# A change to a kernel

A Trainium2 kernel in raw Bass for eight cores. Each change is traced through the code before it is run; then its result is given, and at the end why.

## The inputs

From the reference program:

~~~python
kernel_name = 'mk_flamingo_gated_d2_seqx_r4_2a418d'
~~~

The reference program's inputs, by name, type and shape, before any split over the cores:

~~~text
x: float32 [8, 100, 256]
ctx_768: float32 [8, 361, 192]
mask_BxS2_bk0: bool [8, 361]
g_xattn: float32 [2]
g_ffn: float32 [2]
L0_xattn_Wq: float32 [256, 512]
L0_xattn_Wk: float32 [192, 512]
L0_xattn_Wv: float32 [192, 512]
L0_xattn_Wo: float32 [512, 256]
L0_xattn_bo: float32 [256]
L0_ffn_wf: float32 [256, 256]
L0_ffn_uf: float32 [256, 256]
L0_ffn_bf: float32 [256]
L0_ffn_wi: float32 [256, 256]
L0_ffn_ui: float32 [256, 256]
L0_ffn_bi: float32 [256]
L0_ffn_wc: float32 [256, 256]
L0_ffn_uc: float32 [256, 256]
L0_ffn_bc: float32 [256]
L0_ffn_wo: float32 [256, 256]
L0_ffn_uo: float32 [256, 256]
L0_ffn_bo: float32 [256]
L0_ffn_in_c: float32 [256]
L1_xattn_ln_x_g: float32 [192]
L1_xattn_ln_x_b: float32 [192]
L1_xattn_ln_l_g: float32 [256]
L1_xattn_ln_l_b: float32 [256]
L1_xattn_qn_g: float32 [64]
L1_xattn_kn_g: float32 [64]
L1_xattn_Wq: float32 [256, 256]
L1_xattn_Wkv: float32 [512, 192]
L1_xattn_Wlkv: float32 [512, 256]
L1_xattn_Wo: float32 [256, 256]
L1_xattn_bo: float32 [256]
L1_ffn_router_w: float32 [32, 256]
L1_ffn_router_bias: float32 [32]
L1_ffn_gate_w: float32 [32, 128, 256]
L1_ffn_up_w: float32 [32, 128, 256]
L1_ffn_down_w: float32 [32, 256, 128]
L1_ffn_sgate_w: float32 [512, 256]
L1_ffn_sup_w: float32 [512, 256]
L1_ffn_sdown_w: float32 [256, 512]
~~~

## The kernel

This version passes the check below. Parts that the changes do not touch are left out, as marked.

~~~python
import concourse.bass as bass
from concourse import mybir
from contextlib import ExitStack
NCORES = 8
NB = 8
S = 100
D = 256
KD = D // 128
C = 192
CR = C - 128
L = 361
LE = L + 1
LT = 3
LP = LT * 128
LR = L - 2 * 128
H0 = 8
H1 = 4
DH = 64
I0 = H0 * DH
I1 = H1 * DH
NK1 = LP + S
NE = 32
NSH = 4
GROUP = 4
NGROUPS = (NSH + NE) // GROUP
PART = GROUP * D
EARLY_GROUPS = 2
BIG = 1e30
HEADS0 = NB * H0
# ... lines 30 to 32 left out
class Jobs:
# ... lines 34 to 48 left out
    def bank(self, key):
        return self.banks[self.at[key]]
    def done(self, key):
        return self.at[key] + 1
# ... lines 53 to 58 left out
def build(nc, x, consts_in, ctx, ctx_t, mask, rows, w0, wo0, wffn, wlat, wctx, wo1, wrt, wmoe, ident_in, out):
    F = mybir.dt.float32
# ... lines 61 to 64 left out
    AX = mybir.AxisListType
    with ExitStack() as stack, ExitStack() as early, ExitStack() as late:
        def sb(name, shape, dt=F, where=stack):
            return where.enter_context(nc.sbuf_tensor(name, shape, dt))
# ... lines 69 to 74 left out
        gains = sb("gains", [128, 4])
        half_bias = sb("half_bias", [128, 4])
        qk_gain = sb("qk_gain", [128, 1])
# ... lines 78 to 81 left out
        onesb = sb("onesb", [1, S], BF16)
        mask8 = sb("mask8", [1, L], mybir.dt.uint8)
        maskb = sb("maskb", [1, NK1], BF16)
        bob = sb("bob", [S, 2, D])
        X = sb("X", [S, NB, D])
        Xo = sb("Xo", [S, D])
# ... lines 88 to 94 left out
        nmax = sb("nmax", [S, HEADS0 + H1])
        esum = sb("esum", [S, HEADS0 + H1])
# ... lines 97 to 109 left out
        Wlat = sb("Wlat", [128, KD, 3 * I1])
        Wctx = sb("Wctx", [128, 2, 2 * I1])
        Wo1 = sb("Wo1", [128, KD, D])
        Wrt = sb("Wrt", [128, KD, NE])
        kT1 = sb("kT1", [128, KD, NK1])
        V1 = sb("V1", [128, LT + 1, I1])
# ... lines 116 to 121 left out
        def chunks(ap, k):
            return ap.rearrange("p (k n) -> p k n", k=k)
        w_raw = [sb(f"w_raw{i}", [128, 3 * PART]) for i in range(EARLY_GROUPS)]
# ... lines 125 to 131 left out
        cval = in_slot1(LT * C, 2 * LP, 2)
        kraw = in_slot1(LT * C + 2 * LP, LT * I1, LT)
        ksq = in_slot1(LT * C + 2 * LP + LT * I1, LT * I1, LT)
# ... lines 135 to 149 left out
        zN = sb("zN", [S, D], F, late)
        zT = sb("zT", [128, KD, S], F, late)
        sqs = osb[:, 1, :]
        ssq = sb("ssq", [S, 2 * H1], F, late)
        rq = sb("rq", [S, 2 * H1], F, late)
        qkn = osb[:, 0, :]
        qT1 = sb("qT1", [128, KD, S], F, late)
        P1last = sb("P1last", [S, 512], F, late)
# ... lines 158 to 164 stand in the diff
        prob = sb("prob", [S, NE + 8], F, late)
        rest = sb("rest", [S, NE + 8], F, late)
        top = sb("top", [S, 8], F, late)
        w_tok = sb("w_tok", [S, NE], F, late)
        lmax = sb("lmax", [S, 1], F, late)
        lsum = sb("lsum", [S, 1], F, late)
        lrec = sb("lrec", [S, 1], F, late)
        sil = sb("sil", [128, 2, GROUP * S], F, late)
# ... lines 173 to 180 stand in the diff
                 "plink",
                 "tanh_g", "whi", "zeroed", "biased", "k_split", "q_split", "wv_split", "wo_split", "ct_high", "ct_split",
                 "st0", "rs0", "xn0", "st1", "rs1", "xn1",
                 "j1", "e1a", "e1v", "h1",
# ... lines 185 to 201 stand in the diff
        ld_wq = [sem("ld_wq0"), sem("ld_wq1")]
        ld_we = [sem(f"ld_we{g}") for g in range(NGROUPS)]
        def around0(p, place):
            b, c = divmod(p, H0 // 2)
            n = b + 1
            first = [[("v", b, 2)], [("xt", n), ("wo", b - 1)], [("v", n, 0), ("x1", b - 1)], [("k", n, 1)]]
            if b % 2 == 0:
                second = [[("k", b, 2), ("q", b, 1)], [("k", b, 3), ("gc", b - 2)], [("k", n, 0), ("gf", b - 1)]]
            else:
                second = [[("k", b, 2), ("gc", b - 2)], [("k", b, 3), ("k", n, 0)], [("q", n, 0), ("gf", b - 1)]]
            second.append([("v", n, 1), ("gi", b - 1), ("ot", b)])
            keys = [key for key in (second if place else first)[c] if 0 <= key[1] < NB and (key[0] not in ("xt", "q") or key[1] % 2 == 0)]
            if place == 1 and c < LT and b == 3:
                keys.append(("ct", c))
            if place == 1 and b == NB - 1:
                keys += [[("kv", 0)], [("kv", 1), ("kv", 2)], [], []][c]
# ... lines 218 to 224 stand in the diff
            if key[0] in ("wo", "ct"):
                return "dve"
            return "act" if key[0] in ("ot", "x1", "gf", "gi", "gc", "kv", "kt") else "both"
        J1 = Jobs([bank[i] for i in (4, 5, 0, 1, 6)], [bank[1], bank[6], bank[0]], [bank[i] for i in (4, 5, 3)],
                  [(key, left_by(key)) for key in BEFORE0 + FIRST0 + [k for p in range(HEADS0 // 2) for i in range(2) for k in around0(p, i)] + AFTER0])
        SBANK = [bank[2], bank[3]]
# ... lines 231 to 237 stand in the diff
        @block.sync
        def _(sp):
            def load_ct(b):
                s = b % 2
                if b >= 2:
                    sp.wait_ge(ct_split, b - 1)
                sp.dma_start(cT[:, s, :, :], chunks(ctx_t[b], KD)).then_inc(ld_ct[s], 16)
# ... lines 245 to 251 stand in the diff
            load_half(raw_k, 0, 0, ld_wk)
            load_half(raw_q, 2, 0, ld_wq)
            for i in range(2):
                sp.dma_start(raw_v[:, i * HALF:(i + 1) * HALF], w0[1, i]).then_inc(ld_wv, 16)
            load_half(raw_k, 0, 1, ld_wk)
            load_half(raw_q, 2, 1, ld_wq)
            load_ct(1)
            sp.dma_start(consts[:, :], consts_in).then_inc(ld_small, 16)
            sp.dma_start(bob[:, 0, :], rows[0:D].partition_broadcast(S)).then_inc(ld_small, 16)
            sp.dma_start(bob[:, 1, :], rows[2 * D:3 * D].partition_broadcast(S)).then_inc(ld_small, 16)
            sp.dma_start(bo_row[:, :], rows[D:2 * D].partition_broadcast(1)).then_inc(ld_small, 16)
            sp.dma_start(X[:, 2:NB, :], chunks(x[:, 2 * D:NB * D], NB - 2)).then_inc(ld_xrest, 16)
            load_ct(2)
            sp.dma_start(WF[:, :, :, :], wffn.rearrange("p (g k n) -> p g k n", g=8, k=KD)).then_inc(ld_wf, 16)
            sp.wait_ge(k_split, 2)
            sp.dma_start(raw_k, wo0).then_inc(ld_wo, 16)
            sp.dma_start(ctok, chunks(ctx, LT)).then_inc(ld_ctok, 16)
            sp.dma_start(Wctx[:, :, :], chunks(wctx, KD)).then_inc(ld_l1, 16)
            sp.dma_start(Wlat[:, :, :], chunks(wlat, KD)).then_inc(ld_l1, 16)
            sp.dma_start(Wo1[:, :, :], chunks(wo1, KD)).then_inc(ld_l1, 16)
            sp.dma_start(Wrt[:, :, :], chunks(wrt, KD)).then_inc(ld_l1, 16)
            sp.dma_start(mask8[:, :], mask).then_inc(ld_mask, 16)
            sp.wait_ge(q_split, 2)
            sp.wait_ge(wv_split, 1)
            sp.wait_ge(wo_split, 1)
# ... lines 277 to 288 stand in the diff
        @block.gpsimd
        def _(pool):
            chain = [0]
            def own_result(ins):
                chain[0] += 1
                ins.then_inc(plink, 1)
                pool.wait_ge(plink, chain[0])
            def power(dst, src, width):
                return pool.tensor_tensor(dst, src, nhalf[0:dst.shape[0], 0:width], ALU.pow)
            pool.memset(nhalf[:, :], -0.5).then_inc(init, 1)
            pool.memset(unit[:, :], 1.0).then_inc(init, 1)
            pool.memset(onesb[:, :], 1.0).then_inc(init, 1)
            pool.memset(twos[:, :], 2.0).then_inc(init, 1)
            def split_ct1():
# ... lines 303 to 305 left out
                pool.tensor_tensor(cTs[1][:, 1, :, :], cT[:, 1, :, :], cTs[0][:, 1, :, :].bitcast(F), ALU.subtract).then_inc(ct_split, 1)
            pool.wait_ge(init, 4)
            def power0(b):
                pool.wait_ge(st0, b + 1)
                power(RS[:, 0, b:b + 1], MV[:, 0, b, 1:2], 1).then_inc(rs0, 1)
            def power1(b):
                pool.wait_ge(st1, b + 1)
                power(RS[:, 1, b:b + 1], MV[:, 1, b, 1:2], 1).then_inc(rs1, 1)
            def choose(dst, src, b, done):
                width = src.shape[0]
                if b == 0:
                    pool.tensor_scalar(dst, src, ownb[0:width, 0:1], None, ALU.mult).then_inc(done, 1)
                else:
# ... lines 319 to 321 left out
                    part = scratch[0:width, 0:n]
                    if len(src.shape) == 3:
                        part = chunks(part, KD)
                    own_result(pool.tensor_scalar(part, src, ownb[0:width, b:b + 1], None, ALU.mult))
                    pool.wait_ge(done, b)
                    pool.tensor_tensor(dst, dst, part, ALU.add).then_inc(done, 1)
                    pool.wait_ge(done, b + 1)
            def choose_x(b):
                pool.wait_ge(e1v, J1.emptied(("wo", b))[1])
                choose(Xo[:, :], X[:, b, :], b, own_x)
            def choose_t(b):
                pool.wait_ge(e1a, J1.emptied(("x1", b))[1])
# ... lines 334 to 339 left out
            pool.tensor_tensor(W0H[CR:128, 1, 1, :], src[CR:128, 1, :], W0H[CR:128, 1, 1, :].bitcast(F), ALU.subtract).then_inc(wv_split, 1)
            pool.wait_ge(whi, 6)
            pool.wait_ge(q_split, 1)
            pool.tensor_tensor(Wq0L[:, :, 256:512], half_of(raw_q, 1), W0H[:, 2, :, 256:512].bitcast(F), ALU.subtract).then_inc(q_split, 1)
# ... lines 344 to 348 left out
            pool.tensor_tensor(halves[1], wide, halves[0].bitcast(F), ALU.subtract).then_inc(wo_split, 1)
            pool.wait_ge(ld_small, 16 * 4)
            for b in range(NB):
# ... lines 352 to 356 left out
                if b == 1:
                    pool.wait_ge(cst, 1)
                    power(rstdc[:, :], mvc[:, :, 1], LT).then_inc(crs, 1)
# ... lines 360 to 364 left out
                if b == 2:
                    pool.wait_ge(ld_mask, 16)
                    pool.memset(maskb[:, L:LP], -BIG).then_inc(mask_set, 1)
                    pool.memset(maskb[:, LP:NK1], 0.0).then_inc(mask_set, 1)
                    pool.tensor_scalar(maskb[:, 0:L], mask8[:, :], BIG, -BIG, ALU.mult, ALU.add).then_inc(mask_set, 1)
                if b == NB - 1:
                    pool.wait_ge(kss, 1)
                    own_result(power(rk[:, :], ssk[:, :], LT * H1))
                    view = kraw.rearrange("p t (h d) -> p t h d", d=DH)
                    for i in range(LT):
                        pool.tensor_tensor(view[:, i, :, :], view[:, i, :, :],
                                           rk[:, i * H1:(i + 1) * H1].unsqueeze(2).broadcast_to([128, H1, DH]), ALU.mult).then_inc(knd, 1)
            power1(NB - 1)
            choose_x(NB - 1)
# ... lines 379 to 386 stand in the diff
        def _(pe):
            E1 = {"act": e1a, "dve": e1v}
            def empty(key):
                before = J1.before(key)
                if before:
                    pe.wait_ge(E1[before[0]], before[1])
            def emptied(key):
                eng, n = J1.emptied(key)
# ... lines 395 to 424 left out
            def score0(p):
# ... lines 426 to 431 left out
                lo = b % 2 * S
# ... lines 433 to 440 left out
            def turn_rows(dst, src, n):
                for k in range(n):
                    m = pe.transpose(dst[:, k * S:(k + 1) * S], src[:, k * 128:(k + 1) * 128], ident[0:S, 0:S])
                return m
# ... lines 445 to 457 left out
            def gates(dst, b, g):
                if b == NB - 1:
                    return gates_of_x(dst, b, g)
                for i in range(KD):
                    part = dst[:, i * S:(i + 1) * S]
# ... lines 463 to 467 left out
            def beside(key):
# ... lines 469 to 528 left out
                elif name == "gc":
                    m = gates(dst, b, WC_)
                elif name == "ct":
                    pe.wait_ge(cnd, 1)
                    for k, r in ((0, 128), (1, CR)):
                        m = pe.transpose(dst[0:r, k * 128:(k + 1) * 128], ctok[:, b, k * 128:k * 128 + r], ident[:, :])
                elif name == "kv":
                    if b == 0:
# ... lines 537 to 543 stand in the diff
                        m = pe.transpose(dst[:, k * 128:(k + 1) * 128], kraw[:, b, k * 128:(k + 1) * 128], ident[:, :])
                m.then_inc(j1, 1)
            def keep_busy(n):
                for i in range(n):
                    pe.matmul(bank[3][0:S, :], P[:, 0, 0:S], P[:, 1, :], start=True, stop=True)
# ... lines 549 to 569 left out
            def keep_warm(n, free):
                for i in range(n):
                    pe.matmul(free[0:S, :], ident[:, 0:S], WF[:, 0, :, :], start=True, stop=True)
            for key in AFTER0:
                if key == ("x1", NB - 1):
                    pt_wait(HEADS0 - 2)
                    pt_wait(HEADS0 - 1)
                    pe.wait_ge(expd, HEADS0)
                    pe.wait_ge(celld, NB)
                    for last in AFTER0[-3:]:
                        gates_of_cell(last)
                beside(key)
            pe.wait_ge(expd, HEADS0)
            hx = bank[2][0:S, 0:D]
            pe.matmul(hx, twos[:, :], bo_row[:, :], start=True, stop=False)
# ... lines 585 to 625 stand in the diff
                    pe.wait_ge(v_a, 1)
# ... lines 627 to 645 stand in the diff
            pe.wait_ge(yt_v, 1)
            pe.wait_ge(yt_a, 1)
            for k in range(KD):
                m = pe.matmul(bank[2][0:S, 0:NE], yT[:, k, :], Wrt[:, k, :], start=k == 0, stop=k == KD - 1)
            m.then_inc(logd, 1)
            def gate_up(g):
                pe.wait_ge(ld_we[g], 16)
                for p, (dst, ready, left) in enumerate(((GATE[g % 2], gate_d, sild), (UP[g % 2], up_d, hidd))):
                    w = part(g, p)
                    if g >= 2:
                        pe.wait_ge(left, g - 1)
                    for e in range(GROUP):
                        for k in range(KD):
                            at = (k * GROUP + e) * 128
                            m = pe.matmul(dst[:, e * S:(e + 1) * S], w[:, at:at + 128], yT[:, k, :], start=k == 0, stop=k == KD - 1)
                    m.then_inc(ready, 1)
# ... lines 662 to 674 stand in the diff
            gate_up(0)
            gate_up(1)
            for g in range(NGROUPS):
                down(g)
                if g + 2 < NGROUPS:
                    gate_up(g + 2)
        @block.scalar
        def _(act):
            def job(key):
                act.wait_ge(j1, J1.done(key))
            def copy(dst, src, scale=1.0):
                return act.activation(dst, src, ACT.Copy, scale=scale)
# ... lines 687 to 691 left out
            def high_ct(b):
                s = b % 2
                act.wait_ge(ld_ct[s], 16 * (b // 2 + 1))
                act.wait_ge(j1, J1.done(("k", b - 2, H0 // 2 - 1)))
                copy(cTs[0][:, s, :, :], cT[:, s, :, :]).then_inc(ct_high, 1)
            def exps(g):
# ... lines 698 to 700 left out
                act.activation(P[:, g % 3, 0:L], SBANK[g % AHEAD][0:S, 0:L], ACT.Exp, bias=nmax[:, g:g + 1],
                               accum_out=esum[:, g:g + 1]).then_inc(expd, 1)
            def turned(g):
# ... lines 704 to 706 left out
                copy(PTs[:, g % 2, 0:LT * S], bank[4 + g % 2][:, 0:LT * S]).then_inc(pt_a, 1)
            def out_high(b):
                act.wait_ge(normed, b + 1)
                copy(oTh[:, b % 2, :, :], chunks(oT0[:, :], 4)).then_inc(oth, 1)
            def beside(key):
# ... lines 712 to 717 left out
                if name == "xt":
                    copy(xnT0[0][:, :, :], chunks(src[:, 0:4 * S], KD)).then_inc(h1, 1)
                elif name == "x1":
                    if b >= 2:
                        act.wait_ge(own_t, b - 1)
                    copy(xT2[:, s, :, :], chunks(src[:, 0:KD * S], KD), 2.0).then_inc(e1a, 1)
                elif name == "k":
                    if key[2] == 0 and b >= 2:
                        act.wait_ge(scored, H0 * (b - 1))
                    copy(kT0[0][:, s, key[2], :], src[:, 0:LE]).then_inc(h1, 1)
                elif name == "v":
                    if key[2] == 0 and b >= 2:
                        act.wait_ge(pvd, H0 * (b - 1))
                    copy(v0[:, s, key[2], :], src[:, :]).then_inc(e1a, 1)
                elif name == "q":
                    i = key[2] * 2
                    copy(qT0[0][:, b // 2 % 2, i:i + 2, :], chunks(src[:, 0:4 * S], 2), DH ** -0.5).then_inc(h1, 1)
                elif name == "ot":
                    copy(inverse_t[:, :], src[:, 0:4 * S]).then_inc(e1a, 1)
                elif name == "gf":
# ... lines 738 to 741 left out
                    m.then_inc(e1a, 1)
                elif name == "gi":
                    for i in range(KD):
                        m = act.activation(gate_fi[:, KD + i, :], src[:, i * S:(i + 1) * S], ACT.Tanh, bias=half_bias[:, KD + i:KD + i + 1], scale=0.25)
                    m.then_inc(e1a, 1)
                elif name == "gc":
                    for i in range(KD):
                        m = act.activation(gate_c[:, i, :], src[:, i * S:(i + 1) * S], ACT.Tanh, bias=colv[:, BC + i:BC + i + 1], scale=0.5)
# ... lines 750 to 757 stand in the diff
            act.wait_ge(ld_ct[0], 16)
            high(cTs[0][:, 0, :, :], cT[:, 0, :, :])
            high_half(0, raw_k, 0, ld_wk)
            high_half(2, raw_q, 0, ld_wq)
            for key in BEFORE0[1:]:
                if key == ("q", 0, 0):
                    act.wait_ge(ld_wv, 32)
                    high(W0H[:, 1, :, :], chunks(raw_v, KD))
# ... lines 766 to 774 left out
            act.activation(gains[:, :], rowb[:, 0:4], ACT.Tanh).then_inc(tanh_g, 1)
# ... lines 776 to 787 left out
                if c == 2 and b + 2 < NB:
                    high_ct(b + 2)
            out_high(NB - 1)
            for key in AFTER0:
# ... lines 792 to 815 stand in the diff
            act.activation(logit[:, :], logit[:, :], ACT.Exp).then_inc(lexp, 1)
            def gated(g):
                act.wait_ge(gate_d, g + 1)
                if g >= 2:
                    act.wait_ge(hidd, g - 1)
                act.activation(sil[:, g % 2, :], GATE[g % 2][:, 0:GROUP * S], ACT.Silu).then_inc(sild, 1)
            for g in range(NGROUPS):
                gated(g)
        @block.vector
        def _(dve):
            chain = [0]
            def own_result(ins):
                chain[0] += 1
                ins.then_inc(link, 1)
                dve.wait_ge(link, chain[0])
            def job(key):
                dve.wait_ge(j1, J1.done(key))
            def stats(src, p, b, done):
# ... lines 834 to 836 left out
                if p == 2:
                    dve.tensor_scalar(mv[:, 1:2], mv[:, 1:2], 1.0 + 1e-5, 1e-10, ALU.mult, ALU.add).then_inc(done, 1)
                else:
                    dve.tensor_scalar(mv[:, 1:2], mv[:, 1:2], 1e-5, None, ALU.add).then_inc(done, 1)
            def standardise(dst, src, p, b):
                return dve.tensor_scalar(dst, src, MV[:, p, b, 0:1], RS[:, p, b:b + 1], ALU.subtract, ALU.mult)
            def low(key, dst, src, hi):
                dve.wait_ge(h1, J1.high[key])
                return dve.tensor_tensor(dst, src, hi.bitcast(F), ALU.subtract)
            def low_part(dst, src, hi, n, done):
                dve.wait_ge(whi, n)
                dve.tensor_tensor(dst, src, hi.bitcast(F), ALU.subtract).then_inc(done, 1)
            dve.memset(P[:, :, :], 0.0).then_inc(zeroed, 1)
            def low_half_k(i, n):
# ... lines 851 to 854 left out
                dve.tensor_tensor(W0H[CR:128, 0, 1, cols], src[CR:128, 1, :], W0H[CR:128, 0, 1, cols].bitcast(F), ALU.subtract).then_inc(k_split, 1)
# ... lines 856 to 858 left out
            def low_ct(b):
# ... lines 860 to 862 left out
                dve.tensor_tensor(cTs[1][:, s, :, :], cT[:, s, :, :], cTs[0][:, s, :, :].bitcast(F), ALU.subtract).then_inc(ct_split, 1)
# ... lines 864 to 866 left out
            def maximum(g):
                dve.wait_ge(scored, g + 1)
                dve.tensor_reduce(nmax[:, g:g + 1], SBANK[g % AHEAD][0:S, 0:L], AX.X, ALU.max, negate=True).then_inc(maxed, 1)
            def turned(g):
# ... lines 871 to 873 left out
                dve.tensor_copy(PTs[:, g % 2, 0:LT * S], bank[4 + g % 2][:, 0:LT * S]).then_inc(pt_v, 1)
            def sums_inverted(b):
# ... lines 876 to 878 left out
                dve.tensor_copy(inverse[:, :].rearrange("p (h d) -> p h d", d=DH),
                                esum[:, g0:g0 + H0].unsqueeze(2).broadcast_to([S, H0, DH])).then_inc(recd, 1)
            def beside(key):
# ... lines 882 to 886 left out
                if name == "xt":
                    low(key, xnT0[1][:, :, :], chunks(src[:, 0:4 * S], KD), xnT0[0][:, :, :]).then_inc(e1v, 1)
# ... lines 889 to 891 left out
                elif name == "v":
                    job(key)
                    dve.tensor_copy(v0[0:LR, s, LT - 1, :], src[0:LR, :]).then_inc(e1v, 1)
                elif name == "q":
                    i = key[2] * 2
                    dve.wait_ge(h1, J1.high[key])
                    dve.scalar_tensor_tensor(out=qT0[1][:, b // 2 % 2, i:i + 2, :].rearrange("p k n -> p (k n)"), in0=src[:, 0:4 * S],
                                             scalar=DH ** -0.5, in1=qT0[0][:, b // 2 % 2, i:i + 2, :].bitcast(F).rearrange("p k n -> p (k n)"),
                                             op0=ALU.mult, op1=ALU.subtract).then_inc(e1v, 1)
                elif name == "wo":
                    job(key)
                    dve.scalar_tensor_tensor(out=X[:, b, :], in0=src[0:S, 0:D], scalar=gains[0:S, 0:1], in1=X[:, b, :],
                                             op0=ALU.mult, op1=ALU.add).then_inc(e1v, 1)
                    dve.wait_ge(e1v, J1.emptied(key)[1])
# ... lines 906 to 911 left out
            def normalise(b):
                dve.wait_ge(e1a, J1.emptied(("ot", b))[1])
                dve.wait_ge(pvd, (b + 1) * H0)
                dve.tensor_tensor(oT0[:, :], bank[7][:, 0:4 * S], inverse_t[:, :], ALU.mult).then_inc(normed, 1)
            def out_low(b):
                dve.wait_ge(normed, b + 1)
                dve.wait_ge(oth, b + 1)
                dve.tensor_tensor(oTl[:, b % 2, :, :], chunks(oT0[:, :], 4), oTh[:, b % 2, :, :].bitcast(F), ALU.subtract).then_inc(otl, 1)
            def new_cell(t):
                s = t % 2
                dve.wait_ge(e1a, J1.emptied(("gc", t))[1])
# ... lines 923 to 926 left out
                dve.scalar_tensor_tensor(out=cell2[:, 1 - s, :, :], in0=kept[:, :, :], scalar=0.5, in1=entered[:, :, :],
                                         op0=ALU.mult, op1=ALU.add).then_inc(celld, 1)
            def x1_norm(b):
                dve.wait_ge(rs1, b + 1)
                standardise(XN1[:, b % 2, :], X[:, b, :], 1, b).then_inc(xn1, 1)
# ... lines 932 to 934 left out
            for b in range(2):
                dve.wait_ge(rs0, b + 1)
                standardise(XN0[:, b, :], X[:, b, :], 0, b).then_inc(xn0, 1)
# ... lines 938 to 948 left out
            for p in range(HEADS0 // 2):
# ... lines 950 to 971 left out
                if c == 1 and b == 0:
                    dve.wait_ge(tanh_g, 1)
                    dve.tensor_scalar(half_bias[:, :], colv[:, BF:BF + 4], 0.5, None, ALU.mult).then_inc(biased, 1)
                    dve.tensor_scalar(qk_gain[:, :], colv[:, QN_G:QN_G + 1], colv[:, KN_G:KN_G + 1], DH ** -0.5, ALU.mult, ALU.mult)
                    dve.tensor_scalar(cell2[:, 0, :, :], colv[:, IN_C:IN_C + KD].unsqueeze(2).broadcast_to([128, KD, S]), 2.0, None, ALU.mult).then_inc(celld, 1)
# ... lines 977 to 981 left out
                if c == 0 and b == 1:
# ... lines 983 to 989 left out
                    dve.tensor_scalar(mvc[:, :, 1], mvc[:, :, 1], 1e-5, None, ALU.add).then_inc(cst, 1)
# ... lines 991 to 995 left out
                if c == 2 and b == NB - 1:
                    dve.wait_ge(e1a, J1.emptied(("kv", LT - 1))[1])
                    own_result(dve.tensor_reduce(ssk[:, :], ksq.rearrange("p t (h d) -> p t h d", d=DH), AX.X, ALU.add))
                    dve.tensor_scalar(ssk[:, :], ssk[:, :], 1.0 / DH, 1e-16, ALU.mult, ALU.max).then_inc(kss, 1)
# ... lines 1000 to 1003 left out
                if c >= 2 and ahead:
                    n = b + c
                    dve.wait_ge(rs0, n + 1)
                    standardise(XN0[:, n % 2, :], X[:, n, :], 0, n).then_inc(xn0, 1)
# ... lines 1008 to 1021 left out
            dve.wait_ge(thd, 1)
            dve.memset(P1last[:, NK1:512], 0.0)
            own_result(dve.scalar_tensor_tensor(out=Xo[:, :], in0=th[:, :], scalar=gains[0:S, 2:3], in1=Xo[:, :], op0=ALU.mult, op1=ALU.add))
            stats(Xo[:, :], 2, 0, st2)
            dve.wait_ge(rs2, 1)
            standardise(zN[:, :], Xo[:, :], 2, 0).then_inc(z2d, 1)
            dve.wait_ge(z2d, 1)
            own_result(dve.tensor_tensor(Xo[:, :], Xo[:, :], bob[:, 1, :], ALU.add))
# ... lines 1030 to 1060 stand in the diff
            dve.wait_ge(ytd, 1)
            dve.tensor_copy(yT[:, 0, :], YT[0][:, 0:S]).then_inc(yt_v, 1)
            def hidden(g):
# ... lines 1064 to 1078 stand in the diff
            own_result(dve.tensor_tensor(logit[:, :], bank[2][0:S, 0:NE], rowb[0:S, 4:ROWS], ALU.add))
            own_result(dve.tensor_reduce(lmax[:, :], logit[:, :], AX.X, ALU.max))
            dve.tensor_scalar(logit[:, :], logit[:, :], lmax[:, 0:1], None, ALU.subtract).then_inc(lsub, 1)
            own_result(dve.memset(prob[:, NE:NE + 8], -1.0))
            dve.wait_ge(lexp, 1)
            own_result(dve.tensor_reduce(lsum[:, :], logit[:, :], AX.X, ALU.add))
            own_result(dve.reciprocal(lrec[:, :], lsum[:, :]))
            own_result(dve.tensor_scalar(prob[:, 0:NE], logit[:, :], lrec[:, 0:1], None, ALU.mult))
            own_result(dve.max(top[:, :], prob[:, 0:NE]))
            own_result(dve.memset(top[:, 4:8], -1.0))
            own_result(dve.match_replace(rest[:, :], in_to_replace=top[:, :], in_values=prob[:, :], imm_value=0.0))
            own_result(dve.tensor_tensor(logit[:, :], prob[:, 0:NE], rest[:, 0:NE], ALU.subtract))
            own_result(dve.tensor_reduce(lsum[:, :], logit[:, :], AX.X, ALU.add))
            own_result(dve.tensor_scalar(lsum[:, :], lsum[:, :], 1e-12, None, ALU.max))
            own_result(dve.reciprocal(lrec[:, :], lsum[:, :]))
            dve.tensor_scalar(w_tok[:, :], logit[:, :], lrec[:, 0:1], gains[0:S, 3:4], ALU.mult, ALU.mult).then_inc(w_done, 1)
            dve.wait_ge(w_done, 1)
            hidden(0)
# ... lines 1097 to 1106 stand in the diff
    import concourse.bacc as bacc
    from concourse.bass_utils import run_bass_kernel_spmd as run
    a = {k: np.asarray(v) for k, v in inputs.items()}
    def pad(v):
        return np.concatenate([v, np.zeros(128 * KD - v.shape[0], v.dtype)]).reshape(KD, 128)
    def twice(w):
# ... lines 1113 to 1121 stand in the diff
                           pad(a["L0_ffn_bf"]), pad(a["L0_ffn_bi"]), pad(a["L0_ffn_bc"])])
    def by_partition(w):
        return w.reshape(-1, 128, w.shape[1]).transpose(1, 0, 2).reshape(128, -1)
    def halves(w):
        return np.stack([by_partition(w[:, i * 256:(i + 1) * 256]) for i in range(2)])
    def for_all(v):
        return np.repeat(v[None, :], 128, 0)
    shared = {
# ... lines 1130 to 1150 left out
    shared = {"in_" + k: np.ascontiguousarray(v) for k, v in shared.items()}
# ... lines 1152 to 1157 left out
~~~

## The check

Each version is built for the chip and then run in the instruction-level simulator with its race detector on. The run must end, and the outputs must be finite and agree with the reference within bounds. A version can fail by a data race, a semaphore race, a deadlock, NaN or inf, wrong values, a read of memory that it has not written, or a refusal by the build. The simulator fills memory that was never written with NaN and refuses most reads of bytes that still belong to an earlier tile.

## Change 1, to the kernel above

~~~diff
--- before.py
+++ after.py
@@ -158,7 +158,6 @@
         PT1late = sb("PT1late", [128, 2, 4 * S], F, late)
         P1 = [P[:, h, :] for h in range(H1 - 1)] + [P1last[:, :]]
         PT1 = [PTs[:, h, :] for h in range(2)] + [PT1late[:, h, :] for h in range(2)]
-        o1 = sb("o1", [S, I1], F, late)
         o1T = sb("o1T", [128, KD, S], F, late)
         yT = sb("yT", [128, KD, S], F, late)
         logit = sb("logit", [S, NE], F, late)
@@ -173,8 +172,9 @@
         hid = PTs
         late.close()
         bank = [stack.enter_context(nc.psum_tensor(f"bank{i}", [128, 512], F)) for i in range(8)]
+        SLOT = [0] + list(range(2, NGROUPS)) + [1]
         def part(g, p):
-            return w_raw[g][:, p * PART:(p + 1) * PART]
+            return w_raw[SLOT[g]][:, p * PART:(p + 1) * PART]
         names = ["ld_x", "ld_xrest", "ld_small", "ld_wv", "ld_wo", "ld_ctok", "ld_l1", "ld_wf", "ld_mask", "stored",
                  "init",
                  "link",
@@ -185,17 +185,16 @@
                  "scored", "maxed", "expd", "ptd", "pt_a", "pt_v", "pvd", "recd", "normed", "oth", "otl",
                  "celld", "own_x", "own_t",
                  "cst", "crs", "cnd", "kss", "knd", "mask_set",
-                 "hx_done", "thd", "st2", "rs2", "z2d", "ztd", "zt_a", "zt_v", "qkd", "vd", "sqd", "qss", "rqd", "qknd",
-                 "qktd", "qt_v", "kt_a", "v_a", "scored1", "maxed1", "expd1", "ptd1", "pt1_a", "pt1_v", "pvd1", "normed1",
-                 "otd1", "ot_v", "ot_a", "wod1", "st3", "rs3", "y3d", "ytd", "yt_v", "yt_a",
+                 "hx_done", "thd", "st2", "rs2", "z2d", "ztd", "zt_a", "zt_v", "qkd", "vd", "sqd", "qss", "rqd", "qknd", "qtd", "vcd", "vc_a",
+                 "qktd", "qt_a", "kt_a", "v_a", "scored1", "maxed1", "expd1", "ptd1", "pt1_a", "pt1_v", "pvd1", "ot_a", "wod1", "st3", "rs3", "y3d", "ytd", "yt_v", "yt_a",
                  "logd", "lsub", "lexp", "w_done",
                  "gate_d", "up_d", "sild", "hidd", "downd", "summed"]
         sems = {n: sem(n) for n in names}
         (ld_x, ld_xrest, ld_small, ld_wv, ld_wo, ld_ctok, ld_l1, ld_wf, ld_mask, stored, init, link, plink,
          tanh_g, whi, zeroed, biased, k_split, q_split, wv_split, wo_split, ct_high, ct_split, st0, rs0, xn0, st1, rs1, xn1, j1, e1a, e1v, h1,
          scored, maxed, expd, ptd, pt_a, pt_v, pvd, recd, normed, oth, otl, celld, own_x, own_t, cst, crs, cnd, kss, knd, mask_set,
-         hx_done, thd, st2, rs2, z2d, ztd, zt_a, zt_v, qkd, vd, sqd, qss, rqd, qknd, qktd, qt_v, kt_a, v_a,
-         scored1, maxed1, expd1, ptd1, pt1_a, pt1_v, pvd1, normed1, otd1, ot_v, ot_a, wod1, st3, rs3, y3d, ytd, yt_v, yt_a,
+         hx_done, thd, st2, rs2, z2d, ztd, zt_a, zt_v, qkd, vd, sqd, qss, rqd, qknd, qtd, vcd, vc_a, qktd, qt_a, kt_a, v_a,
+         scored1, maxed1, expd1, ptd1, pt1_a, pt1_v, pvd1, ot_a, wod1, st3, rs3, y3d, ytd, yt_v, yt_a,
          logd, lsub, lexp, w_done, gate_d, up_d, sild, hidd, downd, summed) = (sems[n] for n in names)
         ld_ct = [sem("ld_ct0"), sem("ld_ct1")]
         ld_wk = [sem("ld_wk0"), sem("ld_wk1")]
@@ -218,7 +217,7 @@
             return keys
         BEFORE0 = [("xt", 0), ("k", 0, 0), ("q", 0, 0)]
         FIRST0 = [("k", 0, 1), ("v", 0, 0), ("v", 0, 1)]
-        AFTER0 = [("gc", NB - 2), ("wo", NB - 1)] + [("kt", i) for i in range(LT)] + [(n, NB - 1) for n in ("x1", "gf", "gi", "gc")]
+        AFTER0 = [("gc", NB - 2), ("kt", 0), ("kt", 1), ("wo", NB - 1), ("kt", 2)] + [(n, NB - 1) for n in ("x1", "gf", "gi", "gc")]
         def left_by(key):
             if key[0] == "v":
                 return "dve" if key[2] == LT - 1 else "act"
@@ -231,7 +230,8 @@
         AHEAD = len(SBANK)
         SB1 = [bank[2], bank[3], bank[0], bank[1]]
         PB1 = [bank[4], bank[5], bank[6], bank[7]]
-        ZT, OT, YT = [bank[3], bank[0]], [bank[3], bank[4]], [bank[1], bank[3]]
+        ZT, YT = [bank[5], bank[7]], [bank[1], bank[3]]
+        WB1 = [bank[0], bank[1], bank[3], bank[4]]
         GATE, UP, DOWN = [bank[4], bank[5]], [bank[6], bank[7]], [bank[0], bank[1], bank[2], bank[3]]
         SUMS = 1 + NE
         block = stack.enter_context(nc.Block())
@@ -245,7 +245,7 @@
             def load_half(slot, g, i, done):
                 sp.dma_start(slot[:, i * HALF:(i + 1) * HALF], w0[g, i]).then_inc(done[i], 16)
             def load_group(g):
-                sp.dma_start(w_raw[g][:, :], wmoe[g, :, :]).then_inc(ld_we[g], 16)
+                sp.dma_start(w_raw[SLOT[g]][:, :], wmoe[g, :, :]).then_inc(ld_we[g], 16)
             sp.dma_start(X[:, 0:2, :], chunks(x[:, 0:2 * D], 2)).then_inc(ld_x, 16)
             sp.dma_start(ident[:, :], ident_in).then_inc(ld_x, 16)
             load_ct(0)
@@ -277,12 +277,13 @@
             load_group(0)
             for b in range(3, NB):
                 load_ct(b)
-            sp.wait_ge(j1, J1.done(("kt", LT - 1)))
-            load_group(1)
             sp.wait_ge(pvd, HEADS0)
             sp.wait_ge(j1, J1.done(("wo", NB - 1)))
-            for g in range(EARLY_GROUPS, NGROUPS):
+            for g in range(1, NGROUPS - 1):
                 load_group(g)
+            sp.wait_ge(j1, J1.done(("kt", LT - 1)))
+            sp.wait_ge(vcd, LT)
+            load_group(NGROUPS - 1)
             sp.wait_ge(summed, SUMS)
             sp.dma_start(out, Xo[:, :]).then_inc(stored, 16)
             sp.wait_ge(stored, 16)
@@ -379,8 +380,10 @@
             choose_t(NB - 1)
             pool.wait_ge(st2, 1)
             power(RS[:, 2, 0:1], MV[:, 2, 0, 1:2], 1).then_inc(rs2, 1)
-            pool.wait_ge(qss, 1)
-            power(rq[:, :], ssq[:, :], 2 * H1).then_inc(rqd, 1)
+            for i in range(2):
+                part = slice(i * H1, (i + 1) * H1)
+                pool.wait_ge(qss, i + 1)
+                power(rq[:, part], ssq[:, part], H1).then_inc(rqd, 1)
             pool.wait_ge(st3, 1)
             power(RS[:, 3, 0:1], MV[:, 3, 0, 1:2], 1).then_inc(rs3, 1)
         @block.tensor
@@ -537,7 +540,7 @@
                         pe.wait_ge(ld_l1, 64)
                     emptied(("ct", b))
                     for k, r in ((0, 128), (1, CR)):
-                        m = pe.matmul(dst[:, :], cval[0:r, k, b * 128:(b + 1) * 128], Wctx[0:r, k, :], start=k == 0, stop=k == 1)
+                        m = pe.matmul(dst[:, 0:I1], cval[0:r, k, b * 128:(b + 1) * 128], Wctx[0:r, k, 0:I1], start=k == 0, stop=k == 1)
                 elif name == "kt":
                     pe.wait_ge(knd, LT)
                     for k in range(KD):
@@ -585,41 +588,63 @@
             pe.wait_ge(own_t, NB)
             for k in range(KD):
                 pe.matmul(hx, xT2o[:, k, :], WF[:, WO_, k, :], start=False, stop=False)
+            def mask_to(h):
+                pe.matmul(SB1[h][0:S, 0:NK1], onesb[:, :], maskb[:, :], start=True, stop=False)
+            def context_values(i):
+                dst = (bank[6], bank[6], bank[4])[i][:, i % 2 * I1:(i % 2 + 1) * I1]
+                for k, r in ((0, 128), (1, CR)):
+                    m = pe.matmul(dst, cval[0:r, k, i * 128:(i + 1) * 128], Wctx[0:r, k, I1:2 * I1], start=k == 0, stop=k == 1)
+                m.then_inc(vcd, 1)
+            pe.wait_ge(mask_set, 3)
+            mask_to(2)
+            mask_to(3)
+            context_values(0)
             pe.wait_ge(celld, NB + 1)
             for k in range(KD):
                 m = pe.matmul(hx, cell2[:, NB % 2, k, :], WF[:, UO_, k, :], start=False, stop=k == KD - 1)
             m.then_inc(hx_done, 1)
-            keep_warm(3, bank[6])
+            context_values(1)
+            context_values(2)
+            keep_warm(1, bank[5])
             def turn_to(dsts, src):
                 for k, dst in enumerate(dsts):
                     m = pe.transpose(dst[:, 0:S], src[:, k * 128:(k + 1) * 128], ident[0:S, 0:S])
                 return m
             pe.wait_ge(z2d, 1)
             turn_to(ZT, zN).then_inc(ztd, 1)
+            pe.wait_ge(thd, 1)
+            mask_to(0)
+            mask_to(1)
             pe.wait_ge(zt_v, 1)
             pe.wait_ge(zt_a, 1)
+            def of_latents(dst, lo):
+                for k in range(KD):
+                    m = pe.matmul(dst[0:S, 0:I1], zT[:, k, :], Wlat[:, k, lo:lo + I1], start=k == 0, stop=k == KD - 1)
+                return m
             pe.wait_ge(normed, NB)
             pt_wait(HEADS0 - 2)
             pt_wait(HEADS0 - 1)
-            for k in range(KD):
-                m = pe.matmul(bank[4][0:S, :], zT[:, k, :], Wlat[:, k, 0:2 * I1], start=k == 0, stop=k == KD - 1)
-            m.then_inc(qkd, 1)
-            for k in range(KD):
-                m = pe.matmul(bank[5][0:S, 0:I1], zT[:, k, :], Wlat[:, k, 2 * I1:3 * I1], start=k == 0, stop=k == KD - 1)
-            m.then_inc(vd, 1)
-            pe.wait_ge(mask_set, 3)
-            pe.wait_ge(thd, 1)
-            for h in range(H1):
-                pe.matmul(SB1[h][0:S, 0:NK1], onesb[:, :], maskb[:, :], start=True, stop=False)
-            keep_warm(2, bank[6])
+            pe.wait_ge(vc_a, 2)
+            of_latents(bank[4], I1).then_inc(qkd, 1)
+            for i in range(KD):
+                for k in range(KD):
+                    m = pe.matmul(bank[6][:, i * S:(i + 1) * S], Wlat[:, k, i * 128:(i + 1) * 128], zT[:, k, :], start=k == 0, stop=k == KD - 1)
+            m.then_inc(qtd, 1)
+            of_latents(bank[7], 0).then_inc(qkd, 1)
+            def score1(h, lo, n):
+                o = DH * (h % 2)
+                return pe.matmul(SB1[h][0:S, lo:lo + n], qT1[o:o + DH, h // 2, :], kT1[o:o + DH, h // 2, lo:lo + n], start=False, stop=lo > 0)
+            pe.wait_ge(qt_a, 1)
+            score1(0, 0, LP)
+            score1(1, 0, LP)
             pe.wait_ge(qknd, 1)
-            turn_rows(bank[6], qkn[:, 0:I1], KD)
-            turn_rows(bank[7], qkn[:, I1:2 * I1], KD).then_inc(qktd, 1)
-            pe.wait_ge(qt_v, 1)
+            turn_rows(bank[4][:, I1:512], qkn[:, 0:I1], KD).then_inc(qktd, 1)
+            score1(2, 0, LP)
+            score1(3, 0, LP)
             pe.wait_ge(kt_a, 1)
             for h in range(H1):
-                o = DH * (h % 2)
-                pe.matmul(SB1[h][0:S, 0:NK1], qT1[o:o + DH, h // 2, :], kT1[o:o + DH, h // 2, :], start=False, stop=True).then_inc(scored1, 1)
+                score1(h, LP, S).then_inc(scored1, 1)
+            of_latents(bank[5], 2 * I1).then_inc(vd, 1)
             for h in range(H1):
                 pe.wait_ge(expd1, h + 1)
                 if h == 1:
@@ -627,19 +652,25 @@
                 for i in range(4):
                     m = pe.transpose(PB1[h][:, i * S:(i + 1) * S], P1[h][:, i * 128:(i + 1) * 128], ident[0:S, 0:S])
                 m.then_inc(ptd1, 1)
-            for h in range(H1):
-                pe.wait_ge(pt1_v if h % 2 else pt1_a, h // 2 + 1)
+            def values1(c):
+                pe.wait_ge(pt1_v, c + 1)
+                pe.wait_ge(pt1_a, c + 1)
                 for i, k in enumerate((128, 128, 128, S)):
-                    m = pe.matmul(bank[2][0:S, h * DH:(h + 1) * DH], PT1[h][0:k, i * S:(i + 1) * S], V1[0:k, i, h * DH:(h + 1) * DH],
-                                  start=i == 0, stop=i == 3)
-            m.then_inc(pvd1, 1)
-            pe.wait_ge(normed1, 1)
-            turn_to(OT, o1).then_inc(otd1, 1)
-            pe.wait_ge(ot_v, 1)
-            pe.wait_ge(ot_a, 1)
-            for k in range(KD):
-                m = pe.matmul(bank[0][0:S, 0:D], o1T[:, k, :], Wo1[:, k, :], start=k == 0, stop=k == KD - 1)
-            m.then_inc(wod1, 1)
+                    for e in range(2):
+                        h = 2 * c + e
+                        m = pe.matmul(bank[2][e * DH:(e + 1) * DH, c * S:(c + 1) * S], V1[0:k, i, h * DH:(h + 1) * DH], PT1[h][0:k, i * S:(i + 1) * S],
+                                      start=i == 0, stop=i == 3)
+                        if i == 3:
+                            m.then_inc(pvd1, 1)
+            def out1(c):
+                pe.wait_ge(ot_a, c + 1)
+                for h in (2 * c, 2 * c + 1):
+                    o = DH * (h % 2)
+                    pe.matmul(WB1[h][0:S, 0:D], o1T[o:o + DH, c, :], Wo1[o:o + DH, c, :], start=True, stop=True).then_inc(wod1, 1)
+            values1(0)
+            values1(1)
+            out1(0)
+            out1(1)
             keep_warm(3, bank[6])
             pe.wait_ge(y3d, 1)
             turn_to(YT, zN).then_inc(ytd, 1)
@@ -662,13 +693,14 @@
             def down(g):
                 w = part(g, 2)
                 pe.wait_ge(hidd, g + 1)
+                shared = g == NGROUPS - 1
                 for e in range(GROUP):
-                    if g:
-                        pe.wait_ge(summed, 1 if g == 1 else 1 + (g - 2) * GROUP + e + 1)
-                    dst = DOWN[e if g else 0]
+                    if g and not (shared and e):
+                        pe.wait_ge(summed, (g - 1) * GROUP + e + 1)
+                    dst = DOWN[0 if shared else e]
                     m = pe.matmul(dst[0:S, 0:D], hid[:, g % 2, e * S:(e + 1) * S], w[:, e * D:(e + 1) * D],
-                                  start=g > 0 or e == 0, stop=g > 0 or e == GROUP - 1)
-                    if g or e == GROUP - 1:
+                                  start=not shared or e == 0, stop=not shared or e == GROUP - 1)
+                    if not shared or e == GROUP - 1:
                         m.then_inc(downd, 1)
             pe.wait_ge(pt1_a, 2)
             pe.wait_ge(pt1_v, 2)
@@ -750,8 +782,7 @@
                     m.then_inc(e1a, 1)
                 elif name == "kv":
                     copy(kraw[:, b, :], src[:, 0:I1])
-                    act.activation(ksq[:, b, :], src[:, 0:I1], ACT.Square)
-                    copy(V1[:, b, :], src[:, I1:2 * I1]).then_inc(e1a, 1)
+                    act.activation(ksq[:, b, :], src[:, 0:I1], ACT.Square).then_inc(e1a, 1)
                 elif name == "kt":
                     copy(kT1[:, :, b * 128:(b + 1) * 128], chunks(src[:, 0:D], KD)).then_inc(e1a, 1)
             beside(BEFORE0[0])
@@ -792,24 +823,37 @@
                 beside(key)
             act.wait_ge(hx_done, 1)
             act.activation(th[:, :], bank[2][0:S, 0:D], ACT.Tanh, scale=0.5).then_inc(thd, 1)
+            act.wait_ge(vcd, 2)
+            copy(V1[:, 0:2, :], chunks(bank[6][:, :], 2)).then_inc(vc_a, 1)
+            act.wait_ge(vcd, 3)
+            copy(V1[:, 2, :], bank[4][:, 0:I1]).then_inc(vc_a, 1)
             act.wait_ge(ztd, 1)
             act.activation(zT[:, 1, :], ZT[1][:, 0:S], ACT.Identity, bias=colv[:, LNL_B + 1:LNL_B + 2],
                            scale=colv[:, LNL_G + 1:LNL_G + 2]).then_inc(zt_a, 1)
             act.wait_ge(qkd, 1)
-            act.activation(sqs, bank[4][0:S, :], ACT.Square).then_inc(sqd, 1)
+            act.activation(sqs[:, 0:I1], bank[4][0:S, 0:I1], ACT.Square).then_inc(sqd, 1)
+            act.wait_ge(qtd, 1)
+            act.activation(qT1[:, :, :], chunks(bank[6][:, 0:KD * S], KD), ACT.Identity, scale=qk_gain[:, 0:1]).then_inc(qt_a, 1)
+            act.wait_ge(qkd, 2)
+            act.activation(sqs[:, I1:2 * I1], bank[7][0:S, 0:I1], ACT.Square).then_inc(sqd, 1)
+            act.wait_ge(qktd, 1)
+            copy(kT1[:, :, LP:NK1], chunks(bank[4][:, I1:I1 + KD * S], KD)).then_inc(kt_a, 1)
+            def exps1(h):
+                g = HEADS0 + h
+                act.wait_ge(maxed1, h + 1)
+                act.activation(P1[h][:, 0:NK1], SB1[h][0:S, 0:NK1], ACT.Exp, bias=nmax[:, g:g + 1], scale=rq[:, H1 + h:H1 + h + 1],
+                               accum_out=esum[:, g:g + 1]).then_inc(expd1, 1)
+            exps1(0)
             act.wait_ge(vd, 1)
             copy(V1[0:S, LT, :], bank[5][0:S, 0:I1]).then_inc(v_a, 1)
-            act.wait_ge(qktd, 1)
-            copy(kT1[:, :, LP:NK1], chunks(bank[7][:, 0:KD * S], KD)).then_inc(kt_a, 1)
-            for h in range(H1):
-                g = HEADS0 + h
-                act.wait_ge(maxed1, h + 1)
-                act.activation(P1[h][:, 0:NK1], SB1[h][0:S, 0:NK1], ACT.Exp, bias=nmax[:, g:g + 1], accum_out=esum[:, g:g + 1]).then_inc(expd1, 1)
-            for h in (0, 2):
+            for h in range(1, H1):
+                exps1(h)
+            for h in (1, 2):
                 act.wait_ge(ptd1, h + 1)
                 copy(PT1[h], PB1[h][:, 0:4 * S]).then_inc(pt1_a, 1)
-            act.wait_ge(otd1, 1)
-            copy(o1T[:, 1, :], OT[1][:, 0:S]).then_inc(ot_a, 1)
+            for c in range(2):
+                act.wait_ge(pvd1, 2 * c + 2)
+                copy(o1T[:, c, :], bank[2][:, c * S:(c + 1) * S]).then_inc(ot_a, 1)
             act.wait_ge(ytd, 1)
             copy(yT[:, 1, :], YT[1][:, 0:S]).then_inc(yt_a, 1)
             act.wait_ge(lsub, 1)
@@ -1030,31 +1074,32 @@
             dve.wait_ge(ztd, 1)
             dve.tensor_scalar(zT[:, 0, :], ZT[0][:, 0:S], colv[:, LNL_G:LNL_G + 1], colv[:, LNL_B:LNL_B + 1], ALU.mult, ALU.add).then_inc(zt_v, 1)
             heads = dict(d=DH)
-            dve.wait_ge(sqd, 1)
-            own_result(dve.tensor_reduce(ssq[:, :], sqs.rearrange("p (h d) -> p h d", **heads), AX.X, ALU.add))
-            dve.tensor_scalar(ssq[:, :], ssq[:, :], 1.0 / DH, 1e-16, ALU.mult, ALU.max).then_inc(qss, 1)
+            for i in range(2):
+                part = slice(i * H1, (i + 1) * H1)
+                dve.wait_ge(sqd, i + 1)
+                own_result(dve.tensor_reduce(ssq[:, part], sqs[:, i * I1:(i + 1) * I1].rearrange("p (h d) -> p h d", **heads), AX.X, ALU.add))
+                dve.tensor_scalar(ssq[:, part], ssq[:, part], 1.0 / DH, 1e-16, ALU.mult, ALU.max).then_inc(qss, 1)
             dve.wait_ge(rqd, 1)
             dve.wait_ge(qkd, 1)
-            dve.tensor_tensor(qkn.rearrange("p (h d) -> p h d", **heads), bank[4][0:S, :].rearrange("p (h d) -> p h d", **heads),
-                              rq[:, :].unsqueeze(2).broadcast_to([S, 2 * H1, DH]), ALU.mult).then_inc(qknd, 1)
-            dve.wait_ge(qktd, 1)
-            dve.tensor_scalar(qT1[:, :, :], chunks(bank[6][:, 0:KD * S], KD), qk_gain[:, 0:1], None, ALU.mult).then_inc(qt_v, 1)
+            dve.tensor_tensor(qkn[:, 0:I1].rearrange("p (h d) -> p h d", **heads), bank[4][0:S, 0:I1].rearrange("p (h d) -> p h d", **heads),
+                              rq[:, 0:H1].unsqueeze(2).broadcast_to([S, H1, DH]), ALU.mult).then_inc(qknd, 1)
+            dve.wait_ge(rqd, 2)
             for h in range(H1):
                 g = HEADS0 + h
                 dve.wait_ge(scored1, h + 1)
-                dve.tensor_reduce(nmax[:, g:g + 1], SB1[h][0:S, 0:NK1], AX.X, ALU.max, negate=True).then_inc(maxed1, 1)
-            for h in (1, 3):
-                dve.wait_ge(ptd1, h + 1)
-                dve.tensor_copy(PT1[h], PB1[h][:, 0:4 * S]).then_inc(pt1_v, 1)
+                own_result(dve.tensor_reduce(nmax[:, g:g + 1], SB1[h][0:S, 0:NK1], AX.X, ALU.max, negate=True))
+                dve.tensor_tensor(nmax[:, g:g + 1], nmax[:, g:g + 1], rq[:, H1 + h:H1 + h + 1], ALU.mult).then_inc(maxed1, 1)
+            dve.wait_ge(ptd1, 1)
+            dve.tensor_copy(PT1[0], PB1[0][:, 0:4 * S]).then_inc(pt1_v, 1)
             dve.wait_ge(expd1, H1)
             own_result(dve.reciprocal(esum[:, HEADS0:HEADS0 + H1], esum[:, HEADS0:HEADS0 + H1]))
-            dve.wait_ge(pvd1, 1)
-            dve.tensor_tensor(o1[:, :].rearrange("p (h d) -> p h d", **heads), bank[2][0:S, 0:I1].rearrange("p (h d) -> p h d", **heads),
-                              esum[:, HEADS0:HEADS0 + H1].unsqueeze(2).broadcast_to([S, H1, DH]), ALU.mult).then_inc(normed1, 1)
-            dve.wait_ge(otd1, 1)
-            dve.tensor_copy(o1T[:, 0, :], OT[0][:, 0:S]).then_inc(ot_v, 1)
-            dve.wait_ge(wod1, 1)
-            own_result(dve.scalar_tensor_tensor(out=Xo[:, :], in0=bank[0][0:S, 0:D], scalar=gains[0:S, 1:2], in1=Xo[:, :], op0=ALU.mult, op1=ALU.add))
+            own_result(dve.tensor_scalar(esum[:, HEADS0:HEADS0 + H1], esum[:, HEADS0:HEADS0 + H1], gains[0:S, 1:2], None, ALU.mult))
+            dve.wait_ge(ptd1, 4)
+            dve.tensor_copy(PT1[3], PB1[3][:, 0:4 * S]).then_inc(pt1_v, 1)
+            for h in range(H1):
+                dve.wait_ge(wod1, h + 1)
+                own_result(dve.scalar_tensor_tensor(out=Xo[:, :], in0=WB1[h][0:S, 0:D], scalar=esum[:, HEADS0 + h:HEADS0 + h + 1], in1=Xo[:, :],
+                                                    op0=ALU.mult, op1=ALU.add))
             stats(Xo[:, :], 3, 0, st3)
             dve.wait_ge(rs3, 1)
             standardise(zN[:, :], Xo[:, :], 3, 0).then_inc(y3d, 1)
@@ -1064,15 +1109,17 @@
                 dve.wait_ge(sild, g + 1)
                 dve.wait_ge(up_d, g + 1)
                 if g >= 2:
-                    dve.wait_ge(downd, 1 + (g - 2) * GROUP)
+                    dve.wait_ge(downd, (g - 1) * GROUP)
                 dve.tensor_tensor(hid[:, g % 2, :], UP[g % 2][:, 0:GROUP * S], sil[:, g % 2, :], ALU.mult).then_inc(hidd, 1)
             def add_shared():
-                dve.wait_ge(downd, 1)
+                dve.wait_ge(downd, SUMS)
+                dve.wait_ge(summed, NE)
                 dve.scalar_tensor_tensor(out=Xo[:, :], in0=DOWN[0][0:S, 0:D], scalar=gains[0:S, 3:4], in1=Xo[:, :],
                                          op0=ALU.mult, op1=ALU.add).then_inc(summed, 1)
             def add_expert(r):
-                dve.wait_ge(downd, 1 + r + 1)
-                dve.wait_ge(summed, 1 + r)
+                dve.wait_ge(downd, r + 1)
+                if r:
+                    dve.wait_ge(summed, r)
                 dve.scalar_tensor_tensor(out=Xo[:, :], in0=DOWN[r % GROUP][0:S, 0:D], scalar=w_tok[:, r:r + 1], in1=Xo[:, :],
                                          op0=ALU.mult, op1=ALU.add).then_inc(summed, 1)
             dve.wait_ge(logd, 1)
@@ -1097,10 +1144,10 @@
             for g in range(NGROUPS):
                 if g + 1 < NGROUPS:
                     hidden(g + 1)
-                if g == 0:
+                if g == NGROUPS - 1:
                     add_shared()
                 else:
-                    for r in range((g - 1) * GROUP, g * GROUP):
+                    for r in range(g * GROUP, (g + 1) * GROUP):
                         add_expert(r)
 def kernel(**inputs):
     import numpy as np
@@ -1113,9 +1160,9 @@
         return np.concatenate([w, w[128:]])
     def by_group(w):
         return w.reshape(NGROUPS, GROUP, 128, KD, 128).transpose(0, 4, 3, 1, 2).reshape(NGROUPS, 128, PART)
-    gate_w = np.concatenate([a["L1_ffn_sgate_w"].reshape(NSH, 128, D), a["L1_ffn_gate_w"]])
-    up_w = np.concatenate([a["L1_ffn_sup_w"].reshape(NSH, 128, D), a["L1_ffn_up_w"]])
-    down_w = np.concatenate([a["L1_ffn_sdown_w"].reshape(D, NSH, 128).transpose(1, 0, 2), a["L1_ffn_down_w"]])
+    gate_w = np.concatenate([a["L1_ffn_gate_w"], a["L1_ffn_sgate_w"].reshape(NSH, 128, D)])
+    up_w = np.concatenate([a["L1_ffn_up_w"], a["L1_ffn_sup_w"].reshape(NSH, 128, D)])
+    down_w = np.concatenate([a["L1_ffn_down_w"], a["L1_ffn_sdown_w"].reshape(D, NSH, 128).transpose(1, 0, 2)])
     down_w = down_w.reshape(NGROUPS, GROUP, D, 128).transpose(0, 3, 1, 2).reshape(NGROUPS, 128, PART)
     cols = np.concatenate([pad(a["L1_xattn_ln_x_g"]), pad(a["L1_xattn_ln_x_b"]), pad(a["L1_xattn_ln_l_g"]), pad(a["L1_xattn_ln_l_b"]),
                            np.tile(a["L1_xattn_qn_g"], 2)[None], np.tile(a["L1_xattn_kn_g"], 2)[None], pad(a["L0_ffn_in_c"]),
~~~

### Trace

1. The hunks in order.
 - `o1` is dropped. `SLOT` = [0,2,3,4,5,6,7,8,1] (NGROUPS = 36/4 = 9) maps groups to `w_raw`.
 - Semaphores `qtd, vcd, vc_a, qt_a` are added; `qt_v, normed1, otd1, ot_v` go.
 - `AFTER0` puts `kt 0`, `kt 1` before `wo`. `ZT` moves to banks 5,7; `WB1` = banks 0,1,3,4.
 - sync loads groups 1..7 after `pvd`/`wo`, and group 8 (slot 1) after `kt 2` and `vcd` = 3. Pool splits `rq` in two.
 - PE: early masks, `context_values` in banks 6,6,4, split `q`/`k`/`v`, split scores, `values1` in bank 2, `out1` in `WB1`.
 - ScalarE and VectorE follow; the shared group becomes the last one; the host concatenation is reordered.

2. Slot 1. `context_values` reads `cval` and ends in `vcd` = 3; `kt` reads `kraw`; VectorE's read of `ksq` precedes `kss`, then `knd`, then `kt`. The load waits for both `kt 2` and `vcd, LT`. Slots 2..8 load after `wo 7`, which leaves only `kt 2`, `x1` and the gates to come; `kt 2` reads `kraw` in slot 1 and ends in `kT1`, which is outside those slots. What slots 2..8 overlay is left out, but the printed guards on `pvd` and `wo` are kept.

3. Masks early in banks 0 and 1. Are those banks emptied? The last jobs in banks 0 and 1 are `x1 7`, left by ScalarE, and `wo 7`, left by VectorE. PE has waited `own_t` ≥ 8, which follows `e1a` of `x1 7` and, since Pool runs `choose_x(NB - 1)` before `choose_t(NB - 1)`, `e1v` of `wo 7`. `mask_set` ≥ 3 covers `maskb` and comes after `onesb`. `mask_to(0)` on bank 2 waits `thd`, the reader of `hx`.

4. `context_values`. i = 0 writes bank 6 columns 0:256, i = 1 columns 256:512, i = 2 bank 4 columns 0:256. ScalarE reads bank 6 only at `vcd` ≥ 2, when both bank 6 groups are finished, then bank 4 at `vcd` ≥ 3. The second `start` clears bits only, and the first group is already closed. `of_latents(bank[4], I1)` waits `vc_a` ≥ 2, so both copies are out.

5. Query and key. `k` goes to bank 4 (`qkd` 1), transposed `q` to bank 6 (`qtd`), row `q` to bank 7 (`qkd` 2); bank 7 was `ZT[1]` and `zt_a` was awaited. ScalarE squares bank 4, scales `qT1`, squares bank 7. VectorE takes `sqd` 1 then 2, Pool `qss` 1 then 2, so `rq[:, 0:4]` is for keys and `rq[:, 4:8]` for queries. `qknd` follows the read of bank 4, and `turn_rows` then writes bank 4 columns 256:456, within 512. PE waits only `qt_a` before `score1(0)`, and bank 7 was issued earlier; no cycle.

6. Values of the softmax. The score is unscaled `q` times normalised `k`; `nmax` becomes -max·rq, and Exp uses `scale=rq`, giving exp(rq(s-max)). Masked entries stay hugely negative because rq > 0, and with ssq ≥ 1e-16 it is at most 1e8, so -1e38 is finite. Mask `start=True`, then both score parts with `start=False` over disjoint columns 0:384 and 384:484: the bits are set by the mask, so both add. `qT1` needs `qk_gain`, written far earlier by VectorE, ahead of the `normed` increments ScalarE waited on.

7. P transposes. `PB1` is banks 4..7; bank 5 needs `v_a`, awaited at `h == 1`. `PT1`: VectorE does heads 0 and 3, ScalarE heads 1 and 2. `values1(0)` needs counts 1,1 (heads 0,1); `values1(1)` counts 2,2 (heads 2,3). These match.

8. `values1` accumulation. For c = 0, e = 0 writes bank 2 partitions 0:64 and e = 1 partitions 64:128, interleaved over i. Does the second `start` destroy the first group? The Trainium skill's PSUM page makes the zero region bank × written quadrants; e = 0 owns quadrants 0-1 and e = 1 quadrants 2-3, so they are independent. c = 1 uses columns 100:200 of the same bank and the same quadrants.

9. Who reads bank 2 meanwhile? ScalarE:
 `act.wait_ge(pvd1, 2 * c + 2)`
 `copy(o1T[:, c, :], bank[2][:, c * S:(c + 1) * S])`.
 For c = 0 it waits `pvd1` ≥ 2 and reads bank 2, partitions 0:128, columns 0:100. PE, after the eighth matmul of `values1(0)` raises `pvd1` to 2, goes straight to `values1(1)`, whose only waits are `pt1_v` ≥ 2 and `pt1_a` ≥ 2. `pt1_a` = 2 is raised by ScalarE before its c loop; `pt1_v` = 2 comes from VectorE's copy of `PT1[3]`, after `ptd1` ≥ 4. Neither follows the c = 0 copy. `ot_a` ≥ 1 is awaited only in `out1(0)`, after `values1(1)`. So PE may write bank 2 columns 100:200 in all four quadrants while ScalarE reads columns 0:100 of them.

10. Does disjointness of columns close it? The PSUM page says a collision is per bank × 32-partition quadrant between two different engines, disjoint columns included, with wrong data in the reader and a hardware error. Here the bank and the quadrants coincide. Could a late c = 0 copy be ordered otherwise? With counts `pvd1` = 2, `pt1_v` = 2, `pt1_a` = 2 both instructions are ready, so nothing orders them. The reverse pair, the c = 1 copy, waits `pvd1` ≥ 4 and is closed.

11. Is another shared bank treated this way? `ZT`, `YT`, `WB1` and GATE/UP give each reader its own bank, and step 4 waits for both bank 6 groups. Bank 2 in `values1` is the one place where the wait is missing.

12. Output and experts. `WB1` banks 0,1,3 were score banks, free at `expd1` 4; bank 4 is free at `pt1_v`. `esum` becomes gain/sum, applied per token row, so `o1` is not needed. `down(g)` waits `summed` (g-1)·4+e+1: g = 1, e = 0 gives 1; g = 8, e = 0 gives 29, after bank 0's r = 28. `hidden(8)` waits `downd` 28, groups 0..6. Total `downd` is 32+1 = 33 = `SUMS`, and `add_shared` also waits `summed` 32. PE runs down(0), gate_up(2), down(1), while VectorE runs hidden(1), four adds, hidden(2): every wait is met. Host arrays put experts first and shared last, matching `w_tok` columns 0..31.

13. Weighing. Arithmetic, counts and slots close. The only unclosed place is bank 2: TensorE's `values1(1)` against ScalarE's c = 0 copy, unordered on the same bank and quadrants. The forecast is a PSUM bank conflict reported as a data race; the remaining doubt is whether the detector compares banks or only bytes.

Verdict before the run: it fails with a data race (chance of passing: 24 in 100).

### Result

The version failed with a data race.

~~~text
PsumBankConflict: PSUM bank conflict (core 0): Activation READ(bank2) and the earlier PE WRITE(bank2) both use PSUM bank 2, partitions 0-31, and nothing orders them: the earlier instruction is PE instruction #1398 and engine Activation is only synchronized with PE instructions through #1391.
Prior Instruction I-2235 :  PE Matmult out=[dt.float32@bank2_set+100:[[512, 64], [1, 100]]] in=[dt.float32@PT1late_set+300:[[800, 100], [1, 100]], dt.float32@V1_set+896:[[1024, 100], [1, 64]]] start_tensor_calc=False stop_tensor_calc=True tile_size=(128, 64) tile_position=(0, 0)  update:S[pvd1]++1
Current Instruction I-3120 : ACT Activation wait:S[pvd1]>=2 out=[dt.float32@o1T_set:[[200, 128], [1, 100]]] in=[dt.float32@bank2_set:[[512, 128], [1, 100]], 0, 1, 0] func=ActivationFunctionType.Copy  update:S[ot_a]++1
~~~

## Trying a fix

Step 9 found this fault: PE #1398 (I-2235) is the `i == 3`, `e == 0` matmul of `values1(1)`, while Activation I-3120, the `c == 0` copy, is ordered only through #1391. The two halves need separate banks; bank 5 is drained once `pt1_a` reaches 1.

~~~diff
--- before.py
+++ after.py
@@ -233,4 +233,5 @@
         ZT, YT = [bank[5], bank[7]], [bank[1], bank[3]]
         WB1 = [bank[0], bank[1], bank[3], bank[4]]
+        VB1 = [bank[2], bank[5]]
         GATE, UP, DOWN = [bank[4], bank[5]], [bank[6], bank[7]], [bank[0], bank[1], bank[2], bank[3]]
         SUMS = 1 + NE
@@ -659,5 +660,5 @@
                     for e in range(2):
                         h = 2 * c + e
-                        m = pe.matmul(bank[2][e * DH:(e + 1) * DH, c * S:(c + 1) * S], V1[0:k, i, h * DH:(h + 1) * DH], PT1[h][0:k, i * S:(i + 1) * S],
+                        m = pe.matmul(VB1[c][e * DH:(e + 1) * DH, 0:S], V1[0:k, i, h * DH:(h + 1) * DH], PT1[h][0:k, i * S:(i + 1) * S],
                                       start=i == 0, stop=i == 3)
                         if i == 3:
@@ -854,5 +855,5 @@
             for c in range(2):
                 act.wait_ge(pvd1, 2 * c + 2)
-                copy(o1T[:, c, :], bank[2][:, c * S:(c + 1) * S]).then_inc(ot_a, 1)
+                copy(o1T[:, c, :], VB1[c][:, 0:S]).then_inc(ot_a, 1)
             act.wait_ge(ytd, 1)
             copy(yT[:, 1, :], YT[1][:, 0:S]).then_inc(yt_a, 1)
~~~

The `c == 0` copy reads bank 2 while `values1(1)` writes bank 5. PE has waited `pt1_a` ≥ 2, so the read of `PB1[1]` is over. `out1(1)` waits `ot_a` ≥ 2 before `gate_up(1)` can reuse bank 5, and the logits reuse bank 2 after the same waits. No count changes. The remaining risk is a second fault after this point, in the output projection or the reordered experts, whose counts and banks appear to close. Chance of passing: 89 in 100.

The patched version passed the check.

The pass confirms that the two-bank form is ordered in the simulator; the patched version was not run on a chip. The patch cures the fault and adds no wait, so `values1(1)` may still overlap the c = 0 copy. It gives up only the sharing of bank 2 by both head pairs. "The two halves need separate banks" is too strong: a wait for `ot_a` ≥ 1 before `values1(1)` would also order them. No other printed place needs the mend.

## Why change 1 failed

The deciding rule, bank × quadrant with disjoint columns included, is in the Trainium skill's PSUM page. By that page an overlapping TensorE write and ScalarE read raise `PSUM_COLLISION` and mostly return wrong data, so a chip is at risk whenever they overlap.

Before the change `pvd1` was raised once, after all heads, and only then did VectorE read bank 2; no matmul of that product remained to be issued.

The trace in hindsight. Steps 9 and 10 decided it and hold: the first has the bank, the wait and the pair of instructions, the second the rule. The recounts hold too: eight matmuls per `values1`, `summed` 29 at g = 8, `downd` 28 for `hidden(8)`, `SUMS` 33, score columns 0:384 and 384:484. Step 6's "unscaled `q`" is inexact: `qT1` is scaled by `qk_gain`, and only the factor `rq` is left to Exp, which the rest of that step uses correctly.

The result settles step 13's doubt about bytes or banks: the columns named are disjoint, yet bank 2, partitions 0-31, is reported. The patched version's pass supports step 11's claim that no second place was left open, in the simulator. Step 2's overlay of slots 2..8 rested on left-out lines and on kept guards.

To carry over. When a PSUM result read once after all matmuls is split into parts that one engine drains while TensorE writes the next part, check that the parts lie in different banks or quadrants, or that the next write waits for the drain; disjoint columns do not separate them.
